# A change to a kernel

A Trainium2 kernel in Tile for eight cores. Each change is traced through the code before it is run; then its result is given, and at the end why.

## The inputs

From the reference program:

~~~python
kernel_name = 'mk_adaln_ffn_d1_seqx_r4_18b7fc'
~~~

The reference program's inputs, by name, type and shape, before any split over the cores:

~~~text
x: bfloat16 [64, 64, 1024]
cond_128: bfloat16 [64, 128]
L0_cond_W0: bfloat16 [128, 128]
L0_cond_b0: bfloat16 [128]
L0_cond_W1: bfloat16 [128, 128]
L0_cond_b1: bfloat16 [128]
L0_cond_W2: bfloat16 [128, 8]
L0_cond_b2: bfloat16 [8]
L0_cond_weight: bfloat16 [8, 64, 64, 1]
L0_cond_bias_k: bfloat16 [8, 64]
L0_ffn_w_gate: bfloat16 [2752, 1024]
L0_ffn_w_up: bfloat16 [2752, 1024]
L0_ffn_w_down: bfloat16 [1024, 2752]
~~~

## The kernel

This version passes the check below. Parts that the changes do not touch are left out, as marked.

~~~python
import concourse.bass as bass
import concourse.tile as tile
from concourse import mybir
from concourse.libnrt import PhysicalAddress, get_dma_mask_from_physical, logical_to_physical_core_id
BF = mybir.dt.bfloat16
F32 = mybir.dt.float32
U16 = mybir.dt.uint16
OP = mybir.AluOpType
AF = mybir.ActivationFunctionType
AX = mybir.AxisListType
ET = mybir.EngineType
PS = bass.MemoryType.PSUM
GROUPS = [list(range(8))]
I_DIM = 2752
NEL = I_DIM * 1024
EPS = 1e-5
KB = 1024
def input_shard_spec():
    eight = ("core_a", "core_b", "hbm")
    return {
        "x": (eight, None),
        "cond_128": (eight, None),
        "L0_ffn_w_gate": (eight, None),
        "L0_ffn_w_up": (eight, None),
    }
def kernel(tc: tile.TileContext, ins: dict, outs: list) -> None:
    nc = tc.nc
    out = outs[0]
    x, cond = ins["x"], ins["cond_128"]
    w_gate, w_up, w_down = ins["L0_ffn_w_gate"], ins["L0_ffn_w_up"], ins["L0_ffn_w_down"]
    with (
        tc.tile_pool(name="keep", bufs=1) as keep,
        tc.tile_pool(name="big", bufs=1) as big,
        tc.tile_pool(name="psgu", bufs=2, space=PS) as psgu,
        tc.tile_pool(name="pstr", bufs=3, space=PS) as pstr,
        tc.tile_pool(name="pssm", bufs=1, space=PS) as pssm,
        tc.tile_pool(name="dram", bufs=1, space=bass.MemoryType.DRAM) as dram,
        tc.manual_schedule(engines={ET.PE, ET.DVE, ET.Activation, ET.SP, ET.Pool}),
    ):
        inter = keep.tile([128, 22, 512], BF, name="inter")
        x_sb = keep.tile([128, 4, 1024], BF, name="x_sb")
        identb = keep.tile([128, 128], BF, name="identb")
        thr = keep.tile([128, 2], F32, name="thr")
        thrd = keep.tile([128, 2], F32, name="thrd")
        scal = keep.tile([128, 4], F32, name="scal")
        sumg_all = keep.tile([128, 8, 4], BF, name="sumg_all")
        meet_all = keep.tile([1, 8, 2], F32, name="meet_all")
        met = keep.tile([1, 16], F32, name="met")
        sumd_all = keep.tile([128, 8, 8], BF, name="sumd_all")
        OFF_D = 64 * KB + 22528
        OFF_K = 138 * KB + 512
        OFF_S = 167 * KB + 512
        stD = big.tile([128, 22, 128], BF, name="stD", offset=OFF_S)
        hT = big.tile([128, 8, 512], BF, name="hT", offset=OFF_K)
        stA = [big.tile([128, 2, 8, 128], BF, name=f"stA{t}", offset=OFF_K + (8 + 4 * t) * KB) for t in range(2)]
        gts = [big.tile([128, 2, 512], BF, name=f"gt{i}", offset=OFF_K + (16 + 2 * i) * KB) for i in range(3)]
        uqs = [big.tile([128, 2, 512], BF, name=f"uq{i}", offset=OFF_K + (22 + 2 * i) * KB) for i in range(2)]
        stR = big.tile([128, 2, 8, 88], BF, name="stR", offset=OFF_K + 26 * KB)
        Ag = [big.tile([128, 8, 1, 4, 128], BF, name=f"Ag{i}", offset=8 * KB * i) for i in range(2)]
        Au = big.tile([128, 8, 1, 8, 128], BF, name="Au", offset=16 * KB)
        A1 = big.tile([128, 8, 2, 8, 128], BF, name="A1", offset=32 * KB)
        R1 = big.tile([128, 8, 2, 8, 88], BF, name="R1", offset=64 * KB)
        off = OFF_D
        def early(shape, dt, name):
            nonlocal off
            t = big.tile(shape, dt, name=name, offset=off)
            n = 1
            for s in shape[1:]:
                n *= s
            n *= 4 if dt == F32 else 2
            off += (n + 31) // 32 * 32
            return t
        natD = early([128, I_DIM], BF, "natD")
        natDr = early([128, 704], BF, "natDr")
        abd = early([128, 688], BF, "abd")
# ... lines 76 to 80 left out
        natDt = big.tile([128, 22, 4, 32], BF, name="natDt", offset=off)
# ... lines 82 to 106 left out
        OFF_W = 108 * KB
        Tt = big.tile([128, 4, 4, 256], BF, name="Tt", offset=OFF_W)
        Sb = [big.tile([128, 4, 4, 128], BF, name=f"Sb{i}", offset=OFF_W + 8 * KB + 4 * KB * i) for i in range(3)]
        Fb = [
            [big.tile([128, 256], F32, name=f"F{i}{v}", offset=OFF_W + 20 * KB + 4 * KB * i + KB * v) for v in range(4)]
            for i in range(2)
        ]
        def allgather(cc, k, dst, src, pat):
            inc = cc.remote_dma_broadcast_einops(dst[:], src[:], remote_sem=cc.sems[k], repeat=pat)
            cc.wait_inc(cc.sems[k], inc, acquire=[dst[:]])
        def quant(ap, n, th):
            nc.vector.tensor_scalar(out=ta[:, 0:n], in0=ap, scalar1=-1.0, scalar2=th, op0=OP.mult, op1=OP.is_gt)
            nc.vector.tensor_scalar(out=tb[:, 0:n], in0=ap, scalar1=th, scalar2=None, op0=OP.is_gt)
            nc.vector.tensor_tensor(out=ap, in0=tb[:, 0:n], in1=ta[:, 0:n], op=OP.subtract)
        def transposes(blocks, pt=None, o=0):
            if pt is None:
                pt = pstr.tile([128, 1024], BF, name="tr")
            for ap, kk, wd in blocks:
                nc.tensor.transpose(pt[0:wd, o : o + kk], ap, identb[0:kk, 0:kk])
                o += kk
            return pt
        def own_transposes(nat, t, k0=0, k1=8, pt=None):
            return transposes([(nat[:, t, k * 128 : k * 128 + 128], 128, 128) for k in range(k0, k1)], pt, k0 * 128)
        def rest_transposes(j):
            rst = rstU if j else rstG
            return transposes([(rst[:, k * 128 : k * 128 + 128], 88, 128) for k in range(8)])
        nab = 0
        def absb(src, p, n, dst=None):
            nonlocal nab
            if dst is None:
                dst = ab[nab]
                nab += 1
            nc.vector.tensor_scalar(
                out=dst[0:p, 0:n].bitcast(U16), in0=src.bitcast(U16), scalar1=0x7FFF, scalar2=None, op0=OP.bitwise_and
            )
            return dst
        def colsum(out_ap, src, p, n, first, last):
            cs = [(o, min(128, n - o)) for o in range(0, n, 128)]
            cs.insert(1, cs.pop())
            for i, (o, w) in enumerate(cs):
                nc.tensor.matmul(
                    out_ap[0:w],
                    lhsT=src[0:p, o : o + w],
                    rhs=oneb[0:p, :],
                    start=first and i == 0,
                    stop=last and i == len(cs) - 1,
                )
        with (
            tc.collective(
                replica_groups=GROUPS, shared_outs=[sumg_all[:], Ag[0][:], Ag[1][:], Au[:], A1[:], R1[:], sumd_all[:]], sems=7
            ) as cc,
        ):
            def col(ap):
                return ap.rearrange("(p o) -> p o", o=1)
            nc.vector.memset(warm[:], 0.0)
            nc.vector.memset(ones1[:], 1.0)
            wn = lambda w: w[0:256, :].rearrange("(t p) h -> p t h", p=128)
            nc.sync.dma_start(out=natG[:, 0, :], in_=wn(w_gate)[:, 0, :])
            nc.scalar.dma_start(out=condn[:], in_=cond[:, :])
            nc.sync.dma_start(out=W0b[:], in_=ins["L0_cond_W0"][:, :])
            nc.scalar.dma_start(out=bcol[:, 0:1], in_=col(ins["L0_cond_b0"][:]))
            nc.scalar.dma_start(out=bcol[:, 1:2], in_=col(ins["L0_cond_b1"][:]))
            nc.scalar.activation(out=gel[:], in_=ones1[:], func=AF.Gelu)
            nc.sync.dma_start(out=W1b[:], in_=ins["L0_cond_W1"][:, :])
            nc.sync.dma_start(out=natG[:, 1, :], in_=wn(w_gate)[:, 1, :])
            nc.sync.dma_start(out=b2b[:], in_=ins["L0_cond_b2"][:].rearrange("(o k) -> o k", o=1))
            nc.sync.dma_start(out=rstG[:], in_=w_gate[256:344, :])
            for t in range(2):
                nc.sync.dma_start(out=natU[:, t, :], in_=wn(w_up)[:, t, :])
            nc.sync.dma_start(out=rstU[:], in_=w_up[256:344, :])
            wsrc = ins["L0_cond_weight"][:, :, :, :].rearrange("k o i u -> (k o) (i u)").rearrange("(c p) i -> p c i", p=128)
            nc.sync.dma_start(out=wk[:], in_=wsrc)
            nc.sync.dma_start(out=bk[:], in_=ins["L0_cond_bias_k"][:, :])
            xsrc = x[:, :, :].rearrange("b i h -> (b i) h").rearrange("(m p) h -> p m h", p=128)
            for q in range(2):
                nc.sync.dma_start(out=x_sb[:, :, q * 512 : q * 512 + 512], in_=xsrc[:, :, q * 512 : q * 512 + 512])
            nc.gpsimd.dma_start(out=W2b[:], in_=ins["L0_cond_W2"][:, :])
            nc.gpsimd.memset(identf[:], 0.0)
            nc.gpsimd.affine_select(
                out=identf[:], in_=identf[:], compare_op=OP.not_equal, fill=1.0, base=0, pattern=[[-1, 128]], channel_multiplier=1
            )
            pid_dve = nc.vector.partition_id()
            nc.vector.memset(oneb[:], 1.0)
            nc.vector.memset(oned[:], 1.0)
            nc.vector.memset(row0[:], 0.0)
            for e in range(2):
                nc.vector.memset(row0[64 * e : 64 * e + 1, :], 1.0)
            nc.vector.tensor_copy(out=identb[:], in_=identf[:])
            nc.vector.tensor_add(out=id2[:], in0=identf[:, 0:64], in1=identf[:, 64:128])
            nc.gpsimd.tensor_copy(out=id2e[:], in_=id2[:].unsqueeze(2).broadcast_to([128, 64, 8]))
            pid_pe = nc.tensor.partition_id()
            pwm = psgu.tile([128, 512], F32, name="pg")
            def busy(n, w=512):
                for _ in range(n):
                    nc.tensor.matmul(pwm[:, 0:w], lhsT=warm[:, 0:128], rhs=warm[:, 0:w], start=True, stop=True)
            W1 = early([128, 128], F32, "W1")
            W2 = early([128, 8], F32, "W2")
# ... lines 204 to 208 left out
            pc = pssm.tile([128, 8], BF, name="sm")
# ... lines 210 to 213 left out
            p0 = pssm.tile([128, 8], F32, name="sm")
# ... lines 215 to 220 left out
            p1 = pssm.tile([128, 8], F32, name="sm")
# ... lines 222 to 227 left out
            p2 = pssm.tile([8, 8], F32, name="sm")
# ... lines 229 to 241 left out
            pq = psgu.tile([128, 2], F32, name="pu")
# ... lines 243 to 251 left out
            pa = pssm.tile([128, 5, 8], F32, name="sm")
# ... lines 253 to 266 left out
            Rc = early([128, 4, 64, 8], BF, "Rc")
            def rc(eng, c, b1=8):
                eng.tensor_tensor(
                    out=Rc[:, c, :, 0:b1],
                    in0=id2e[:, :, 0:b1],
                    in1=attb[:, c, 0:b1].unsqueeze(1).broadcast_to([128, 64, b1]),
                    op=OP.mult,
                )
# ... lines 275 to 284 left out
            ptu1 = own_transposes(natU, 1)
            colsum(pq[:, 1:2], aU1, 128, 1024, False, False)
            colsum(pq[:, 1:2], aUr, 88, 1024, False, True)
            for dst in (acc[:], acc2[:, 0:2]):
                nc.scalar.activation(out=dst, in_=pq[:], func=AF.Copy, scale=0.5 / NEL, bias=0.5 * EPS / 1024)
            nc.gpsimd.tensor_tensor(out=acc2[:, 2:4], in0=acc[:], in1=acc2[:, 0:2], op=OP.subtract)
            allgather(cc, 0, sumg_all, acc2, "R p f -> S p R f")
            pbB = psgu.tile([128, 512], F32, name="pg")
            for b in range(8):
                nc.tensor.matmul(
                    pbB[:, b * 64 : b * 64 + 64],
                    lhsT=attT[:, b : b + 1].broadcast_to([8, 128]),
                    rhs=bk[:],
                    start=b == 0,
                    stop=b == 7,
                )
            agbB = early([128, 512], BF, "agbB")
            nc.scalar.copy(out=agbB[:], in_=pbB[:])
            nc.vector.tensor_copy(out=stR[:, 0, :, :], in_=ptr[0][:, 0:704].rearrange("p (a b) -> p a b", a=8))
            pid_pool = nc.gpsimd.partition_id()
            for n in range(2):
                row = nc.gpsimd.snap(pid_pool * 64 + n * 512)
                nc.gpsimd.dma_start(out=natD[64 * n : 64 * n + 64, :], in_=w_down[bass.ds(row, 64), :])
            pw = [psgu.tile([128, 4, 64], F32, name="pu"), pssm.tile([128, 4, 64], F32, name="sm")]
            order = (0, 2, 1, 3)
            for i, c in enumerate(order):
                for e in range(2):
                    nc.tensor.matmul(
                        pw[e][64 * e : 64 * e + 64, :, :],
                        lhsT=wk[:, c, :],
                        rhs=Rc[:, c, :, :].rearrange("p o (m e) -> p e m o", e=2)[:, e, :, :],
                        start=i == 0,
                        stop=i == 3,
                    )
            ptr.append(rest_transposes(1))
            nc.scalar.copy(out=aw[0:64, :, :], in_=pw[0][0:64, :, :])
            nc.scalar.copy(out=stA[0][:, 1, :, :], in_=ptu0[:].rearrange("p (a b) -> p a b", a=8))
            nc.vector.tensor_copy(out=aw[64:128, :, :], in_=pw[1][64:128, :, :])
            halves = [(t, j, k0) for t in range(2) for j in range(2) for k0 in (0, 4)]
            def cmp(i, buf, sign):
                if i < 8:
                    t, j, k0 = halves[i]
                    nc.vector.tensor_scalar(
                        out=buf[:, i % 2 * 512 : i % 2 * 512 + 512],
                        in0=stA[t][:, j, k0 : k0 + 4, :].rearrange("p a b -> p (a b)"),
                        scalar1=sign,
                        scalar2=thr[:, j : j + 1],
                        op0=OP.mult,
                        op1=OP.is_gt,
                    )
# ... lines 335 to 354 left out
            def hmat(q, on_act):
                if q == 3:
                    ph = [pool.tile([128, 2, 4, 64], F32, name=n) for pool, n in ((pstr, "tr"), (pssm, "sm"))]
                else:
                    ph = [psgu.tile([128, 2, 4, 64], F32, name=n) for n in ("pg", "pu")]
# ... lines 360 to 380 left out
                def evacuate(on, kks=(0, 1)):
                    for e in range(2):
# ... lines 383 to 386 left out
                        for kk in kks:
# ... lines 388 to 391 left out
                            else:
                                nc.vector.tensor_tensor(
                                    out=dst[:, kk, :, :], in0=ph[e][:, kk, :, :], in1=agv[:, :, e, :], op=OP.add
                                )
                return evacuate
            ACT, DVE, MIX = (True, True), (False, False), (False, True)
# ... lines 398 to 400 left out
            psb = pssm.tile([128, 32], F32, name="sm")
            nc.tensor.matmul(psb[:], lhsT=oneb[:].broadcast_to([128, 128]), rhs=sumg_all[:].rearrange("p r f -> p (r f)"), start=True, stop=True)
            nc.vector.tensor_reduce(out=thr[:], in_=psb[:].rearrange("p (x f) -> p f x", f=2), axis=AX.X, op=OP.add)
            ev(nc.vector, (1,))
            hmat(1, (ACT, ACT))(nc.scalar)
# ... lines 406 to 408 left out
            B21, B22 = (hT[:, 4:8, n * 256 : n * 256 + 256] for n in range(2))
            sub = lambda eng, o, x0, x1: eng.tensor_tensor(out=o, in0=x0, in1=x1, op=OP.subtract)
            ev = hmat(3, (ACT, MIX))
            own_quant(0)
            allgather(cc, 1, Ag[0], stA[0][:, 0:1, 0:4, :], "R p a b c -> S p R a b c")
            own_quant(1, lambda: ev(nc.vector))
            ev(nc.scalar)
            nc.scalar.copy(out=stA[1][:, 1, :, :], in_=ptu1[:].rearrange("p (a b) -> p a b", a=8))
            nc.scalar.copy(out=stR[:, 1, :, :], in_=ptr[1][:, 0:704].rearrange("p (a b) -> p a b", a=8))
            allgather(cc, 6, Ag[1], stA[0][:, 0:1, 4:8, :], "R p a b c -> S p R a b c")
            for k in (0, 2):
                sub(nc.gpsimd, T1[:, k : k + 2], B12[:, k : k + 2], B11[:, k : k + 2])
            own_quant(2)
            own_quant(3)
            allgather(cc, 2, Au, stA[0][:, 1:2, :, :], "R p a b c -> S p R a b c")
            for k in (0, 2):
                sub(nc.gpsimd, T3[:, k : k + 2], B22[:, k : k + 2], B12[:, k : k + 2])
            hTf = [hT[:, k, :] for k in range(8)]
            def gate(lg):
                pg = psgu.tile([128, 512], F32, name="pg")
                for k in range(8):
                    nc.tensor.matmul(pg[:], lhsT=lg(k), rhs=hTf[k], start=k == 0, stop=k == 7)
                gs = keep.tile([128, 512], BF, name="gs", bufs=2)
                nc.scalar.copy(out=gs[:], in_=pg[:])
                return gs
            def up(lu):
                pu = psgu.tile([128, 512], F32, name="pu")
                for k in range(8):
                    nc.tensor.matmul(pu[:], lhsT=lu(k), rhs=hTf[k], start=k == 0, stop=k == 7)
                return pu
            def glu(dst, pu, gs):
                nc.vector.tensor_tensor(out=dst, in0=pu[:], in1=gs[:], op=OP.mult)
            def own_glu(t, pu, gs):
                us = keep.tile([128, 512], BF, name="us")
                nc.scalar.copy(out=us[:], in_=pu[:])
                nc.gpsimd.tensor_tensor(out=own_dst(t), in0=us[:], in1=gs[:], op=OP.mult)
            def own_dst(t):
                sv = nc.gpsimd.snap(pid_pool % 8)
                return inter[:, bass.ds(sv * 2 + t, 1), :].rearrange("p a b -> p (a b)")
            gs0 = gate(lambda k: stA[0][:, 0, k, :])
            pu0 = up(lambda k: stA[0][:, 1, k, :])
            own_glu(0, pu0, gs0)
            nc.vector.memset(stD[64:128, 21, :], 0.0)
            nc.gpsimd.memset(inter[64:128, 21, :], 0.0)
            own_quant(4)
            own_quant(5)
            own_quant(6)
            own_quant(7)
            allgather(cc, 3, A1, stA[1], "R p a b c -> S p R a b c")
            sub(nc.vector, T2, B22, T1)
            gs1 = gate(lambda k: stA[1][:, 0, k, :])
            def rest_quant(j):
                quant(stR[:, j, :, :].rearrange("p a b -> p (a b)"), 704, thr[:, j : j + 1])
                if j:
                    allgather(cc, 4, R1, stR, "R p a b c -> S p R a b c")
            def down_blocks(i):
                if i < 4:
                    nc.vector.transpose(
                        out=natDt[:, 4 * i : 4 * i + 4, :, :].rearrange("p (r u) q o -> p r (u q o)", u=2),
                        in_=natD[:].rearrange("p (r i) -> p r i", r=8)[:, 2 * i : 2 * i + 2, 0:256],
                    )
                else:
                    nc.vector.transpose(
                        out=natDt[:, 16:22, :, :].rearrange("p c q o -> p (c q o)")[:, 0:704], in_=natDr[:]
                    )
            def down_move():
                for pb in range(4):
                    for q in range(4):
                        c = 22 if q < 2 else 21
                        nc.sync.dma_start(
                            out=stD[32 * q : 32 * q + 32, 0:c, 32 * pb : 32 * pb + 32],
                            in_=natDt[32 * pb : 32 * pb + 32, 0:c, q, :],
                        )
            def down_abs(i):
                cols = slice(i * 688, i * 688 + 688)
                nc.scalar.activation(out=abd[:], in_=natD[:, cols], func=AF.Abs, accum_out=accd[:, i : i + 1])
            def down_exchange():
                nc.gpsimd.tensor_copy(out=sumd_mine[:, 0:4], in_=accd[:])
                nc.gpsimd.tensor_tensor(out=sumd_mine[:, 4:8], in0=accd[:], in1=sumd_mine[:, 0:4], op=OP.subtract)
                allgather(cc, 5, sumd_all, sumd_mine, "R p f -> S p R f")
            def down_scale():
                psb2 = pssm.tile([128, 64], F32, name="sm")
# ... lines 491 to 496 left out
                )
                nc.vector.tensor_reduce(out=thrd[:, 1:2], in_=psb2[:], axis=AX.X, op=OP.add)
                nc.vector.tensor_scalar(
                    out=thrd[:, 0:1], in0=thrd[:, 1:2], scalar1=0.5 / NEL, scalar2=0.5 * EPS, op0=OP.mult, op1=OP.add
                )
            def down_quant(c0, c1):
                quant(stD[:, c0:c1, :].rearrange("p a b -> p (a b)"), (c1 - c0) * 128, thrd[:, 0:1])
            def scales():
                ts = nc.vector.tensor_scalar
                ts(out=scal[:, 0:2], in0=thr[:, 0:2], scalar1=2.0, scalar2=-EPS, op0=OP.mult, op1=OP.add)
                ts(out=scal[:, 2:3], in0=thrd[:, 0:1], scalar1=2.0, scalar2=-EPS, op0=OP.mult, op1=OP.add)
                nc.vector.tensor_tensor(out=scal[:, 3:4], in0=scal[:, 0:1], in1=scal[:, 1:2], op=OP.mult)
                nc.vector.tensor_tensor(out=scal[:, 3:4], in0=scal[:, 3:4], in1=scal[:, 2:3], op=OP.mult)
            R2 = big.tile([128, 8, 1408], BF, name="R2", offset=0)
            def relayout(eng, k, j):
                cp = eng.copy if eng is nc.scalar else eng.tensor_copy
                if j == 0:
                    cp(out=R2[:, k, 0:704].rearrange("p (r i) -> p r i", r=8), in_=R1[:, :, 0, k, :])
                else:
                    cp(out=R2[:, k, 768:1384].rearrange("p (r i) -> p r i", r=7), in_=R1[:, 0:7, 1, k, :])
            def relayout_last(i):
                if i == 0:
                    nc.gpsimd.tensor_copy(out=R2[:, :, 1384:1408], in_=R1[:, 7, 1, :, 0:24])
                else:
                    nc.gpsimd.tensor_copy(out=R2[:, :, 704:768], in_=R1[:, 7, 1, :, 24:88])
            ids = {}
            def ident(eng, pid, j):
                if (eng, j) not in ids:
                    ids[eng, j] = eng.snap((pid + j) % 8)
                return ids[eng, j]
            class Task:
                def __init__(self, up_, blocks=None, r2=None, gt=None, dst=None, after=None):
                    self.a, self.after = None, after
                    self.up, self.blocks, self.r2, self.gt, self.dst = up_, blocks, r2, gt, dst
                def lw(self, i, k):
                    if self.r2 is not None:
                        return R2[:, k, self.r2[i] : self.r2[i] + 128]
                    buf, j, q = self.blocks[i]
                    if j is None:
                        return buf(slice(k, k + 1)).rearrange("p a b -> p (a b)")
                    sp = ident(nc.tensor, pid_pe, j)
                    if isinstance(buf, list):
                        buf, k = buf[k // 4], k % 4
                    return buf[:, bass.ds(sp, 1), q, k, :].rearrange("p a b -> p (a b)")
                def A(self, eng, pid, i, h):
                    if self.r2 is not None:
                        return R2[:, 4 * h : 4 * h + 4, self.r2[i] : self.r2[i] + 128]
                    buf, j, q = self.blocks[i]
                    if j is None:
                        return buf(slice(4 * h, 4 * h + 4))
                    sv = ident(eng, pid, j)
                    if isinstance(buf, list):
                        buf, h = buf[h], 0
                    return buf[:, bass.ds(sv, 1), q, 4 * h : 4 * h + 4, :].rearrange("p a k b -> p (a k) b")
            tasks = []
            def add_pair(gb, ub, dst, at=None):
                gt = keep.tile([128, 2, 512], BF, name="gt", bufs=3) if False else None
                g = Task(False, *gb)
                u = Task(True, *ub, gt=g, dst=dst)
                return g, u
            def slot_dst(j, t):
                def f(eng, pid, c0, c1):
                    sv = ident(eng, pid, j)
                    return inter[:, bass.ds(sv * 2 + t, 1), c0:c1].rearrange("p a b -> p (a b)")
                return f
            def fix_dst(c):
                return lambda eng, pid, c0, c1: inter[:, c, c0:c1]
            r2_at = lambda i: (i * 128, i * 128 + 128)
            prs = []
# ... lines 566 to 582 left out
            def mixed_after(t):
                gm = keep.tile([128, 512], BF, name="us")
                nc.gpsimd.tensor_tensor(out=own_dst(1), in0=t.q[:, 0, :], in1=gs1[:], op=OP.mult)
                nc.scalar.copy(out=gm[0:64, :], in_=t.q[64:128, 1, :])
                nc.gpsimd.tensor_tensor(out=inter[0:64, 21, :], in0=t.q[0:64, 1, :], in1=gm[0:64, :], op=OP.mult)
# ... lines 588 to 592 left out
            def prep(n):
                if n >= len(tasks):
                    return
                t = tasks[n]
                S = t.S = Sb[n % 3]
                S1, S2, S3, S4 = (S[:, i, :, :] for i in range(4))
                v, g = (nc.vector, pid_dve), (nc.gpsimd, pid_pool)
                sub(nc.gpsimd, S3, t.A(*g, 0, 0), t.A(*g, 1, 0))
                nc.vector.tensor_tensor(out=S1, in0=t.A(*v, 1, 0), in1=t.A(*v, 1, 1), op=OP.add)
                sub(nc.vector, S2, S1, t.A(*v, 0, 0))
                sub(nc.vector, S4, t.A(*v, 0, 1), S2)
            rl = [(k, j) for k in range(8) for j in range(2)]
            sides = []
            def side():
                if sides:
                    relayout(nc.scalar, *sides.pop(0))
            def prod(ps, lw, rhs, start=False):
                for k in range(4):
                    nc.tensor.matmul(
                        ps[:], lhsT=lw(k), rhs=rhs[:, k, :], start=start and k == 0, stop=k == 3, skip_group_check=not start
                    )
            def gated(t, i):
                nc.gpsimd.tensor_tensor(
                    out=t.dst[i](nc.gpsimd, pid_pool, 0, 512), in0=t.q[:, i, :], in1=t.gt.q[:, i, :], op=OP.mult
                )
            def finish(t):
                prod(t.b, lambda k: t.lw(1, 4 + k), T4)
                p1 = t.F[0]
                add = lambda o, x0, x1: nc.vector.tensor_tensor(out=o, in0=x0, in1=x1, op=OP.add)
                add(t.q[:, 1, 0:256], t.b[:], p1[:])
                if t.up:
                    gated(t, 1)
                if t.after:
                    t.after(t)
            nq = [0, 0]
            def first(n):
                t = tasks[n]
                t.a = pstr.tile([128, 256], F32, name="tr") if n == 1 else psgu.tile([128, 256], F32, name="pg")
                t.F = Fb[n % 2]
                prod(t.a, lambda k: t.lw(0, k), B11, start=True)
                nc.scalar.copy(out=t.F[0][:], in_=t.a[:])
            def run(n):
                t = tasks[n]
                S = t.S
                sw = lambda i: lambda k: S[:, i, k, :]
                add = lambda o, x0, x1: nc.vector.tensor_tensor(out=o, in0=x0, in1=x1, op=OP.add)
                if t.a is None:
                    first(n)
                a = t.a
                c = psgu.tile([128, 256], F32, name="pu")
                t.q = (uqs[nq[1] % 2] if t.up else gts[nq[0] % 3])
                nq[t.up] += 1
                p1, p5, V, Q = t.F
                def P3():
                    prod(a, lambda k: t.lw(0, 4 + k), B21)
                    nc.scalar.copy(out=t.q[:, 0, 0:256], in_=a[:])
                def P5():
                    prod(c, sw(0), T1, start=True)
                    nc.scalar.copy(out=p5[:], in_=c[:])
                    side()
                if n == 0:
                    first(1)
                    P3()
                    P5()
                t.b = pstr.tile([128, 256], F32, name="tr")
                side()
                prod(t.b, sw(1), T2, start=True)
                add(V[:], t.b[:], p1[:])
                if n:
                    P5()
                nc.gpsimd.tensor_tensor(out=Q[:], in0=p1[:], in1=p5[:], op=OP.add)
                if n not in (0, 1, 4):
                    prep(n + 2)
                if n == 1:
                    prep(2)
                if n:
                    P3()
                    finish(tasks[n - 1])
                prod(c, sw(3), B22)
                add(t.q[:, 0, 256:512], c[:], V[:])
                if t.up:
                    gated(t, 0)
                side()
                side()
                prod(t.b, sw(2), T3)
                add(t.q[:, 1, 256:512], t.b[:], Q[:])
                if n == 0:
                    sub(nc.vector, T4, B21, T2)
                if n in (1, 4):
                    prep(n + 2)
            prep(0)
            prep(1)
            def step(n):
                run(n)
                if n == 1:
                    nc.gpsimd.tensor_copy(
                        out=natDr[:].rearrange("p (r i) -> p r i", r=8),
                        in_=natD[:].rearrange("p (r i) -> p r i", r=8)[:, :, 256:344],
                    )
                if n in (2, 3):
                    rest_quant(n - 2)
                if n < 4:
                    down_abs(n)
                for i, at_ in enumerate((1, 4, 5, 5, 6)):
                    if n == at_:
                        down_blocks(i)
# ... lines 699 to 704 left out
                    down_move()
                if 10 <= n < 13:
                    c = (0, 8, 15, 22)
                    down_quant(c[n - 10], c[n - 9])
                if n == 7:
                    sides.extend(rl)
                if n in (8, 10):
                    relayout_last(n // 10)
            for n in range(13):
                step(n)
        D = big.tile([128, 8, 22, 128], BF, name="D", offset=64 * KB)
        Sd = big.tile([128, 4, 11, 256], BF, name="Sd", offset=22 * KB)
        Td = [
            big.tile([128, 8, 11, 64], BF, name=f"Td{i}", offset=at * KB) for i, at in enumerate((44, 0, 116, 11))
        ]
        p3a, xv, xpa, p1a = (big.tile([128, 512], F32, name=f"dn{i}", offset=(108 + 2 * i) * KB) for i in range(4))
        p1s = [p1a, big.tile([128, 512], F32, name="p1b", offset=56 * KB)]
        p3s = [p3a, big.tile([128, 512], F32, name="p3b", offset=60 * KB)]
        xps = [xpa, big.tile([128, 512], F32, name="xpb", offset=114 * KB)]
        bs = [big.tile([128, 512], F32, name=f"bs{m}", offset=(110 - 2 * m) * KB) for m in range(2)]
        Tj = [big.tile([128, 4, 5, 64], BF, name=f"Tj{i}", offset=at) for i, at in enumerate((60 * KB, 11 * KB, 135 * KB + 512, 14 * KB))]
        Sj = [big.tile([128, 5, 128], BF, name=f"Sj{i}", offset=OFF_K + 24 * KB + 1280 * i) for i in range(4)]
        Yj = big.tile([128, 4, 64], BF, name="Yj", offset=62 * KB + 512)
        p1j, p5j, Vj, Qj = (
            big.tile([128, 256], F32, name=f"fj{i}", offset=at) for i, at in enumerate((112 * KB, 58 * KB, 59 * KB, 55 * KB))
        )
        o = big.tile([128, 4, 1024], BF, name="o", offset=127 * KB + 512)
        dst = out[:, :, :].rearrange("b i h -> (b i) h").rearrange("(r m p) h -> m p r h", r=8, p=128)
        half = [(0, 256), (256, 256)]
        parts = [[(0, 512)], half]
        pieces = [(0, 0, 0, 512), (1, 0, 0, 512), (0, 1, 0, 512), (2, 1, 0, 512), (2, 0, 0, 512)]
        for mm, n in ((1, 1), (3, 1), (3, 0)):
            pieces += [(mm, n, c0, w) for c0, w in half]
        at = {i: OFF_K + 8 * KB * (i - 2) for i in range(2, 5)}
        at.update({i: (64 + 4 * (i - 5)) * KB for i in range(5, 11)})
        allo = {}
        def landing(i0, i1, more=()):
            for i in range(i0, i1):
                w = pieces[i][3]
                if i in at:
                    allo[i] = big.tile([128, 8, w], BF, name=f"allo{i}", offset=at[i])
                else:
                    allo[i] = dram.tile([128, 8, w], BF, name=f"allo{i}")
            return tc.collective(
                replica_groups=GROUPS, shared_outs=[allo[i][:] for i in range(i0, i1)] + [t[:] for t in more], sems=i1 - i0 + len(more)
            )
        with (
            tc.collective(replica_groups=GROUPS, shared_outs=[D[:]], sems=1) as cc,
        ):
            allgather(cc, 0, D, stD, "R p a b -> S p R a b")
            def down_S(c0, c1):
                S1, S2, S3, S4 = (Sd[:, i, c0:c1, :] for i in range(4))
                A11, A21 = (inter[:, c0:c1, i * 256 : i * 256 + 256] for i in range(2))
                A12, A22 = (inter[:, 11 + c0 : 11 + c1, i * 256 : i * 256 + 256] for i in range(2))
                nc.vector.tensor_tensor(out=S1, in0=A21, in1=A22, op=OP.add)
                sub(nc.vector, S2, S1, A11)
                sub(nc.vector, S3, A11, A21)
                sub(nc.vector, S4, A12, S2)
            J11, J12 = (D[:, 4 * n : 4 * n + 4, 11:16, 0:64] for n in range(2))
            J21, J22 = (D[:, 4 * n : 4 * n + 4, 16:21, 0:64] for n in range(2))
            Tj1, Tj2, Tj3, Tj4 = (t[:] for t in Tj)
            for n in range(13, 20):
                run(n)
                if 15 <= n < 19:
                    down_S(*((0, 1), (1, 2), (2, 4), (4, 6))[n - 15])
            sub(nc.gpsimd, Tj1, J12, J11)
            p1_first = psgu.tile([128, 512], F32, name="pg")
            def P1_chunks(c0, c1):
                for c in range(c0, c1):
                    nc.tensor.matmul(
                        p1_first[:], lhsT=inter[:, c, 0:128], rhs=D[:, :, c, 0:64], start=c == 0, stop=c == 10
                    )
            P1_chunks(0, 4)
            finish(tasks[-1])
            P1_chunks(4, 11)
            sub(nc.gpsimd, Tj3, J22, J12)
            X11, X21 = (inter[:, 11:16, t : t + 128] for t in (0, 128))
            X12, X22 = (inter[:, 16:21, t : t + 128] for t in (0, 128))
            Sj1, Sj2, Sj3, Sj4 = (t[:] for t in Sj)
            sub(nc.gpsimd, Yj[:], D[:, 0:4, 21, 0:64], D[:, 4:8, 21, 0:64])
            B11, B12 = (D[:, :, 0:11, 64 * n : 64 * n + 64] for n in range(2))
            B21, B22 = (D[:, :, 11:22, 64 * n : 64 * n + 64] for n in range(2))
            T1, T2, T3, T4 = (t[:] for t in Td)
            e11, e12 = (stD[:, 0:11, 64 * n : 64 * n + 64] for n in range(2))
            e21, e22 = (stD[:, 11:22, 64 * n : 64 * n + 64] for n in range(2))
            sub(nc.vector, e11, e12, e11)
            sub(nc.vector, e12, e22, e12)
            sub(nc.vector, e22, e22, e11)
            sub(nc.vector, e21, e21, e22)
            own_T = (e11, e22, e12, e21)
            q = tasks[-1].q
            nc.vector.tensor_tensor(out=inter[:, 20, :], in0=q[:, 1, :], in1=q[:, 0, :], op=OP.mult)
            nc.vector.tensor_tensor(out=Sj1, in0=X21, in1=X22, op=OP.add)
            sub(nc.vector, Sj2, Sj1, X11)
            sub(nc.vector, Sj3, X11, X21)
            sub(nc.vector, Sj4, X12, Sj2)
            sub(nc.vector, Tj2, J22, Tj1)
            sub(nc.vector, Tj4, J21, Tj2)
        with landing(0, 5, (meet_all, *Td)) as cc:
            inc_T = {}
            for i in (1, 0, 2, 3):
                inc_T[i] = cc.remote_dma_broadcast_einops(
                    Td[i][:], own_T[i], remote_sem=cc.sems[6 + i], repeat="R p a b -> S p R a b"
                )
            def arrived(i):
                cc.wait_inc(cc.sems[6 + i], inc_T[i], acquire=[Td[i][:]])
            cc_of = [(cc, i) for i in range(5)]
            def dprod(ps, lw, rhs, c0, w, start=False):
                s0 = c0 // 64
                for c in range(11):
                    nc.tensor.matmul(
                        ps[:],
                        lhsT=lw(c),
                        rhs=rhs[:, s0 : s0 + w // 64, c, :],
                        start=start and c == 0,
                        stop=c == 10,
                        skip_group_check=not start,
                    )
            def scaled_add(x, y, out_):
                nc.vector.scalar_tensor_tensor(
                    out=out_, in0=x, scalar=scal[:, 3:4], in1=y, op0=OP.mult, op1=OP.add
                )
            sent = 0
            def send(*parts_):
                m, n, c0, w = pieces[sent]
                o0 = n * 512 + c0
                for ps, base in parts_:
                    scaled_add(ps, base, o[:, m, o0 : o0 + w // len(parts_)])
                    o0 += w // len(parts_)
                sent_from_o()
            def sent_from_o():
                nonlocal sent
                m, n, c0, w = pieces[sent]
                cols = slice(n * 512 + c0, n * 512 + c0 + w)
                nc.scalar.dma_start(out=dst[m, :, 0, cols], in_=o[:, m, cols])
                cc_, i = cc_of[sent]
                send_to_rank0(tc, cc_, cc_.sems[i], allo[sent], o[:, m, cols], dst[m, :, 1:8, cols])
                sent += 1
            xs = lambda mm, n, c0, w: x_sb[:, mm, n * 512 + c0 : n * 512 + c0 + w]
            def A(m, i, h):
                t0 = i * 256 + m * 128
                return lambda c: inter[:, 11 * h + c, t0 : t0 + 128]
            def S(m, i):
                return lambda c: Sd[:, i, c, m * 128 : m * 128 + 128]
            banks = {}
            def P1(m):
                a = psgu.tile([128, 512], F32, name=("pg", "pu")[m]) if m else p1_first
                if m:
                    dprod(a, A(m, 0, 0), B11, 0, 512, start=True)
                nc.scalar.copy(out=p1s[m][:], in_=a[:])
            def jprod(ps, X, Y, start=False):
                for c in range(5):
                    nc.tensor.matmul(
                        ps[:], lhsT=X[:, c, :], rhs=Y[:, :, c, :], start=start and c == 0, stop=c == 4, skip_group_check=not start
                    )
            def jlast(ps, m, Y):
                t0 = m * 128
                nc.tensor.matmul(ps[:], lhsT=inter[:, 21, t0 : t0 + 128], rhs=Y, start=False, stop=True, skip_group_check=True)
            def P2():
                L0, L1 = (D[:, 4 * n : 4 * n + 4, 21, 0:64] for n in range(2))
                lo, hi = slice(0, 256), slice(256, 512)
                a = psgu.tile([128, 256], F32, name="pg")
                c = psgu.tile([128, 256], F32, name="pu")
                b = pstr.tile([128, 256], F32, name="tr")
                jprod(a, X11, J11, start=True)
                nc.scalar.copy(out=p1j[:], in_=a[:])
                jprod(b, Sj2, Tj2, start=True)
                nc.vector.tensor_tensor(out=Vj[:], in0=b[:], in1=p1j[:], op=OP.add)
                scaled_add(Vj[:], bs[0][:, hi], bs[0][:, hi])
                jprod(c, Sj1, Tj1, start=True)
                nc.scalar.copy(out=p5j[:], in_=c[:])
                scaled_add(p1j[:], bs[1][:, lo], bs[1][:, lo])
                down_S(6, 8)
                jprod(a, X12, J21)
                jlast(a, 0, L0)
                jprod(c, Sj4, J22)
                jlast(c, 0, L1)
                send((a[:], bs[0][:, lo]), (c[:], bs[0][:, hi]))
                nc.vector.tensor_tensor(out=Qj[:], in0=p1j[:], in1=p5j[:], op=OP.add)
                scaled_add(Qj[:], bs[1][:, hi], bs[1][:, hi])
                jprod(b, Sj3, Tj3)
                jlast(b, 1, L1)
                down_S(8, 11)
                scaled_add(b[:], bs[1][:, hi], o[:, 1, hi])
                return b
            def P2_end(b):
                lo, hi = slice(0, 256), slice(256, 512)
                jprod(b, X22, Tj4)
                jlast(b, 1, Yj[:])
                scaled_add(b[:], bs[1][:, lo], o[:, 1, lo])
                sent_from_o()
            def P3(m, ps=None):
                for c0, w in ps or parts[m]:
                    banks["c", m, c0] = psgu.tile([128, w], F32, name=("pu", "pg")[m])
                    dprod(banks["c", m, c0], S(m, 3), B22, c0, w, start=True)
            def minus_P3(m):
                p1, p3, xp = p1s[m], p3s[m], xps[m]
                scaled_add(p1[:], xs(m + 2, 0, 0, 512), xp[:])
                for c0, w in parts[m]:
                    f = slice(c0, c0 + w)
                    nc.vector.tensor_tensor(out=p3[:, f], in0=p1[:, f], in1=banks["c", m, c0][:], op=OP.subtract)
                for c0, w in parts[m]:
                    f = slice(c0, c0 + w)
                    scaled_add(p3[:, f], xs(m + 2, 1, c0, w), p3[:, f])
            def P6(m):
                for c0, w in parts[m]:
                    f = slice(c0, c0 + w)
                    banks["b", m, c0] = b = pstr.tile([128, w], F32, name="tr")
                    dprod(b, S(m, 1), T2, c0, w, start=True)
                    nc.vector.tensor_tensor(out=xv[:, f], in0=b[:], in1=p1s[m][:, f], op=OP.add)
                    scaled_add(xv[:, f], xs(m, 1, c0, w), xv[:, f])
            def P5(m):
                for c0, w in parts[m]:
                    f = slice(c0, c0 + w)
                    dprod(banks["c", m, c0], S(m, 0), T1, c0, w)
                    send((banks["c", m, c0][:], xv[:, f]))
                    scaled_add(banks["c", m, c0][:], p3s[m][:, f], p3s[m][:, f])
            def P7(m):
                for c0, w in parts[m]:
                    dprod(banks["b", m, c0], S(m, 2), T3, c0, w)
                    send((banks["b", m, c0][:], p3s[m][:, c0 : c0 + w]))
            def P4(m):
                for c0, w in parts[m]:
                    dprod(banks["b", m, c0], A(m, 1, 1), T4, c0, w)
                    send((banks["b", m, c0][:], xps[m][:, c0 : c0 + w]))
            P1(0)
            P1(1)
            for m in range(2):
                scaled_add(p1s[m][:], xs(m, 0, 0, 512), bs[m][:])
            b = P2()
            P3(0)
            P2_end(b)
            inc = cc.remote_dma_broadcast_einops(
                meet_all[:], thr[0:1, :], remote_sem=cc.sems[5], repeat="R p f -> S p R f"
            )
            cc.wait_inc(cc.sems[5], inc, acquire=[meet_all[:]])
            nc.gpsimd.tensor_copy(out=met[:], in_=meet_all[:].rearrange("p r f -> p (r f)"))
            minus_P3(0)
            P3(1, half[:1])
            arrived(1)
            P6(0)
            arrived(0)
            P5(0)
            arrived(2)
            P7(0)
            P3(1, half[1:])
            minus_P3(1)
            arrived(3)
            P4(0)
            P6(1)
        with landing(5, 11) as cc:
            cc_of += [(cc, i) for i in range(6)]
            P5(1)
            P7(1)
            P4(1)
def send_to_rank0(tc, cc, sem, allo, src, dst):
    for arm in tc.SwitchCoreId([ET.Pool, ET.SP], n=256):
        node = arm.node_id_4 & 1
# ... lines 963 to 966 left out
        if r == 0:
            cc.wait_entry_barrier(synchronizes=[allo[:]])
            cc.wait_inc(sem, sum(bin(k).count("1") for k in masks[1:]), acquire=[allo[:]])
            tc.nc.sync.dma_start(out=dst, in_=allo[:, 1:8, :])
        else:
            pa = PhysicalAddress.from_phys(phys[0])
            cc.remote_dma(
                allo[:, r, :], src, remote_sem=sem, pid=pa.pnc, routing_id=pa.rid, dma_engine_mask=masks[r]
            )
~~~

## The check

Each version is built for the chip and then run in the instruction-level simulator with its race detector on. The run must end, and the outputs must be finite and agree with the reference within bounds. A version can fail by a data race, a semaphore race, a deadlock, NaN or inf, wrong values, a read of memory that it has not written, or a refusal by the build. The simulator fills memory that was never written with NaN and refuses most reads of bytes that still belong to an earlier tile. Tile gives a tile its slot at its first write; tiles of one tag take their slots in the order in which the code first writes them, while other ready work may be reordered; a deadlock over slots is found when the kernel is built. The race detector takes semaphore waits and drains, with what follows from them, as order. Queue order serves between TensorE's matmuls and transposes, except in the row-tile case below; on another engine it does not order a compute instruction's write after an earlier compute instruction's read, whatever the distance. It also counts as data races, when nothing orders them, two engines on one PSUM bank and 32-partition quadrant, reads included; two matmuls from different row tiles of one tiling mode into one bank and quadrant; and two Pool instructions in which different Q7 cores both read or both write the same 16 partitions, the cores being counted from each operand's start partition. A wait on an engine's compute instruction covers its earlier compute instructions. Most reads of SBUF or PSUM bytes last written under another tensor's name are refused, padding included.

## Change 1, to the kernel above

~~~diff
--- before.py
+++ after.py
@@ -180,6 +180,8 @@
             xsrc = x[:, :, :].rearrange("b i h -> (b i) h").rearrange("(m p) h -> p m h", p=128)
             for q in range(2):
                 nc.sync.dma_start(out=x_sb[:, :, q * 512 : q * 512 + 512], in_=xsrc[:, :, q * 512 : q * 512 + 512])
+            pid_sp = nc.sync.partition_id()
+            rows_sp = [nc.sync.snap(pid_sp * 64 + n * 512) for n in range(2)]
             nc.gpsimd.dma_start(out=W2b[:], in_=ins["L0_cond_W2"][:, :])
             nc.gpsimd.memset(identf[:], 0.0)
             nc.gpsimd.affine_select(
@@ -302,9 +304,9 @@
             nc.scalar.copy(out=agbB[:], in_=pbB[:])
             nc.vector.tensor_copy(out=stR[:, 0, :, :], in_=ptr[0][:, 0:704].rearrange("p (a b) -> p a b", a=8))
             pid_pool = nc.gpsimd.partition_id()
+            nc.gpsimd.memset(natD[:, 0:1], 0.0)
             for n in range(2):
-                row = nc.gpsimd.snap(pid_pool * 64 + n * 512)
-                nc.gpsimd.dma_start(out=natD[64 * n : 64 * n + 64, :], in_=w_down[bass.ds(row, 64), :])
+                nc.sync.dma_start(out=natD[64 * n : 64 * n + 64, :], in_=w_down[bass.ds(rows_sp[n], 64), :])
             pw = [psgu.tile([128, 4, 64], F32, name="pu"), pssm.tile([128, 4, 64], F32, name="sm")]
             order = (0, 2, 1, 3)
             for i, c in enumerate(order):
@@ -752,22 +754,30 @@
             tc.collective(replica_groups=GROUPS, shared_outs=[D[:]], sems=1) as cc,
         ):
             allgather(cc, 0, D, stD, "R p a b -> S p R a b")
-            def down_S(c0, c1):
+            def down_S(c0, c1, eng=nc.vector):
                 S1, S2, S3, S4 = (Sd[:, i, c0:c1, :] for i in range(4))
                 A11, A21 = (inter[:, c0:c1, i * 256 : i * 256 + 256] for i in range(2))
                 A12, A22 = (inter[:, 11 + c0 : 11 + c1, i * 256 : i * 256 + 256] for i in range(2))
-                nc.vector.tensor_tensor(out=S1, in0=A21, in1=A22, op=OP.add)
-                sub(nc.vector, S2, S1, A11)
-                sub(nc.vector, S3, A11, A21)
-                sub(nc.vector, S4, A12, S2)
+                eng.tensor_tensor(out=S1, in0=A21, in1=A22, op=OP.add)
+                sub(eng, S2, S1, A11)
+                sub(eng, S4, A12, S2)
+                sub(eng, S3, A11, A21)
             J11, J12 = (D[:, 4 * n : 4 * n + 4, 11:16, 0:64] for n in range(2))
             J21, J22 = (D[:, 4 * n : 4 * n + 4, 16:21, 0:64] for n in range(2))
             Tj1, Tj2, Tj3, Tj4 = (t[:] for t in Tj)
+            e11, e12 = (stD[:, 0:11, 64 * n : 64 * n + 64] for n in range(2))
+            e21, e22 = (stD[:, 11:22, 64 * n : 64 * n + 64] for n in range(2))
             for n in range(13, 20):
                 run(n)
-                if 15 <= n < 19:
-                    down_S(*((0, 1), (1, 2), (2, 4), (4, 6))[n - 15])
-            sub(nc.gpsimd, Tj1, J12, J11)
+                if 15 <= n < 18:
+                    down_S(*((0, 1), (1, 2), (2, 4))[n - 15])
+                if n == 17:
+                    sub(nc.vector, e11, e12, e11)
+                    sub(nc.vector, e12, e22, e12)
+                if n == 18:
+                    sub(nc.vector, e22, e22, e11)
+                    sub(nc.vector, e21, e21, e22)
+            sub(nc.vector, Tj1, J12, J11)
             p1_first = psgu.tile([128, 512], F32, name="pg")
             def P1_chunks(c0, c1):
                 for c in range(c0, c1):
@@ -777,20 +787,15 @@
             P1_chunks(0, 4)
             finish(tasks[-1])
             P1_chunks(4, 11)
-            sub(nc.gpsimd, Tj3, J22, J12)
+            sub(nc.vector, Tj3, J22, J12)
+            down_S(4, 8, nc.gpsimd)
             X11, X21 = (inter[:, 11:16, t : t + 128] for t in (0, 128))
             X12, X22 = (inter[:, 16:21, t : t + 128] for t in (0, 128))
             Sj1, Sj2, Sj3, Sj4 = (t[:] for t in Sj)
-            sub(nc.gpsimd, Yj[:], D[:, 0:4, 21, 0:64], D[:, 4:8, 21, 0:64])
+            sub(nc.vector, Yj[:], D[:, 0:4, 21, 0:64], D[:, 4:8, 21, 0:64])
             B11, B12 = (D[:, :, 0:11, 64 * n : 64 * n + 64] for n in range(2))
             B21, B22 = (D[:, :, 11:22, 64 * n : 64 * n + 64] for n in range(2))
             T1, T2, T3, T4 = (t[:] for t in Td)
-            e11, e12 = (stD[:, 0:11, 64 * n : 64 * n + 64] for n in range(2))
-            e21, e22 = (stD[:, 11:22, 64 * n : 64 * n + 64] for n in range(2))
-            sub(nc.vector, e11, e12, e11)
-            sub(nc.vector, e12, e22, e12)
-            sub(nc.vector, e22, e22, e11)
-            sub(nc.vector, e21, e21, e22)
             own_T = (e11, e22, e12, e21)
             q = tasks[-1].q
             nc.vector.tensor_tensor(out=inter[:, 20, :], in0=q[:, 1, :], in1=q[:, 0, :], op=OP.mult)
@@ -801,11 +806,15 @@
             sub(nc.vector, Tj2, J22, Tj1)
             sub(nc.vector, Tj4, J21, Tj2)
         with landing(0, 5, (meet_all, *Td)) as cc:
+            inc = cc.remote_dma_broadcast_einops(
+                meet_all[:], thr[0:1, :], remote_sem=cc.sems[5], repeat="R p f -> S p R f"
+            )
             inc_T = {}
             for i in (1, 0, 2, 3):
                 inc_T[i] = cc.remote_dma_broadcast_einops(
                     Td[i][:], own_T[i], remote_sem=cc.sems[6 + i], repeat="R p a b -> S p R a b"
                 )
+            down_S(8, 11, nc.gpsimd)
             def arrived(i):
                 cc.wait_inc(cc.sems[6 + i], inc_T[i], acquire=[Td[i][:]])
             cc_of = [(cc, i) for i in range(5)]
@@ -874,7 +883,6 @@
                 jprod(c, Sj1, Tj1, start=True)
                 nc.scalar.copy(out=p5j[:], in_=c[:])
                 scaled_add(p1j[:], bs[1][:, lo], bs[1][:, lo])
-                down_S(6, 8)
                 jprod(a, X12, J21)
                 jlast(a, 0, L0)
                 jprod(c, Sj4, J22)
@@ -884,7 +892,6 @@
                 scaled_add(Qj[:], bs[1][:, hi], bs[1][:, hi])
                 jprod(b, Sj3, Tj3)
                 jlast(b, 1, L1)
-                down_S(8, 11)
                 scaled_add(b[:], bs[1][:, hi], o[:, 1, hi])
                 return b
             def P2_end(b):
@@ -934,9 +941,6 @@
             b = P2()
             P3(0)
             P2_end(b)
-            inc = cc.remote_dma_broadcast_einops(
-                meet_all[:], thr[0:1, :], remote_sem=cc.sems[5], repeat="R p f -> S p R f"
-            )
             cc.wait_inc(cc.sems[5], inc, acquire=[meet_all[:]])
             nc.gpsimd.tensor_copy(out=met[:], in_=meet_all[:].rearrange("p r f -> p (r f)"))
             minus_P3(0)
~~~

### Trace

1. The diff, hunk by hunk.
 - SP gets `pid_sp` and two snapped rows `rows_sp`.
 - Pool gets `memset(natD[:, 0:1], 0.0)`. The two `natD` loads move from Pool to SP.
 - `down_S` gains an `eng` argument, and S4 now precedes S3. The `e11..e22` views move ahead of the loop, and their in-place subtractions on `stD` move into it, at n = 17 and 18.
 - `down_S(4, 6)` leaves n = 18. `Tj1`, `Tj3` and `Yj` go from Pool to DVE. `down_S(4, 8, nc.gpsimd)` follows `finish`.
 - In `landing(0, 5, ...)` the `meet_all` broadcast comes first, then the four Td broadcasts, then `down_S(8, 11, nc.gpsimd)`.
 - `down_S(6, 8)` and `down_S(8, 11)` leave `P2`. The late `meet_all` broadcast goes, and its `wait_inc` stays.

2. `natD` rows: on core 7 the rows are 7*64 = 448 and 448 + 512 = 960, so 64 rows end at 1024. These are the old values. The memset covers column 0 of all 128 partitions, and both DMAs then write all 128 partitions. This is a tracked write after write between Pool and SP. SP is a legal HWDGE issuer, with no cast and no transpose. SP is held until the memset, and its earlier loads have already been issued. Nothing the memset needs comes from a later SP instruction in the printed lines.

3. `down_S` reorder: S4 = A12 - S2 needs S2, which is written just before it, and S3 = A11 - A21 needs neither. The values are unchanged. On Pool every operand is bf16 in SBUF and starts at partition 0, so each Q7 core reads only its own 16 partitions. The Trainium skill's warning about stale reads across cores needs partitions that a different core wrote, which is not the case here.

4. Coverage of `Sd`: (0,1), (1,2), (2,4) on DVE, then (4,8) and (8,11) on Pool, give chunks 0 to 10 once each. (4,8) reads `inter` 4..7 and 15..18. (8,11) reads 8..10 and 19..21, and it comes after `inter[:, 20, :]` is written on DVE. Every read keeps its place after the writes that feed it.

5. `stD` in place: could the n = 17 subtraction overwrite bytes that `allgather(cc, 0, D, stD, ...)` still sends? The order of the four subtractions is preserved, giving T1 = e12-e11, T3 = e22-e12, T2 = e22-T1 and T4 = e21-T2. The read of `stD` by the broadcast is a tracked access, so DVE waits for it. That broadcast needs only the peers' entry into the D collective, which precedes n = 13. No loop arises here.

6. `Tj1` on DVE before `finish(tasks[-1])`: DVE now waits for D before the add in `finish`. D depends on work before n = 13 on every core, and PE's `P1_chunks(0, 4)` already waited for D at this point. The add is delayed only.

7. Placements in the landing.
 - `Td` is at (44, 0, 116, 11) KB, each 8*11*64*2 = 11264 bytes = 11 KB. `Td[3]` therefore holds 11..22 KB.
 - `Tj` pieces take 4*5*64*2 = 2560 bytes. `Tj2` is at 11..13.5 KB and `Tj4` at 14..16.5 KB. Both lie inside `Td[3]`.
 - `Tj2` is read by `jprod(b, Sj2, Tj2, start=True)` in `P2`, and `Tj4` by `jprod(b, X22, Tj4)` in `P2_end`. Both run inside this collective.
 - So no peer may write `Td[3]` on a core until that core's PE has passed `P2_end`. The ready signal for `Td[3]` must follow it; otherwise a read of `Tj4` would meet bytes of another tile.

8. What must precede `P2_end` on PE? The code runs `b = P2()`, `P3(0)`, `P2_end(b)`. `P3(0)` calls `dprod(..., S(m, 3), B22, ...)` with c from 0 to 10, reading `Sd[:, 3, c, 0:128]`. PE needs S4 for chunks 8, 9 and 10 before it can reach the `Tj4` product. `tc.manual_schedule` lists `ET.PE`, so PE keeps the written order, and MATMULs start and complete in program order, as the Trainium skill's TensorE page states, so `P2_end` cannot pass a stalled `P3(0)`.
 - Before the change, DVE wrote those chunks inside `P2`, behind DVE and PE work only.
 - Now Pool writes them in `down_S(8, 11, nc.gpsimd)`, traced after the broadcasts, `i = 3` included.

9. Can Pool pass the `i = 3` broadcast before its destination is free? `tc.manual_schedule` lists `ET.Pool`, so Pool keeps the written order. `send_to_rank0` switches over `[ET.Pool, ET.SP]`: its rank-0 arm issues on `nc.sync`, and the other arms call `cc.remote_dma`, which points to Pool as the issuer of remote DMAs. The DMA page of the Trainium skill says that DMA engines do not wait on semaphores and that the wait sits on the issuing sequencer before dispatch. If Pool issues the `Td[3]` broadcast, Pool stands at it until every peer's `Td[3]` is ready. The resulting chain is:
 - Pool at broadcast 3 waits for the peers' `Td[3]` to be ready;
 - a peer's readiness waits for its `P2_end`, which reads `Tj4`;
 - that peer's `P2_end` waits for its `P3(0)` at c = 8;
 - `P3(0)` waits for `down_S(8, 11)` on that peer's Pool;
 - that Pool stands at its own broadcast 3.

 All eight cores run the same code, so the cycle closes. With one ready signal for the whole collective, Pool would stop at the `meet_all` broadcast already, and the cycle is the same.

10. Could the old version have had this cycle? There Pool had no work between the broadcasts and `P2_end` that PE, ACT or DVE needed: `down_S(6, 8)` and `down_S(8, 11)` were on DVE, and the sends only consume `o`. A stopped Pool was harmless. The removed lines are what kept the chain open.

11. `meet_all` moved: `thr[0:1, :]` was written long before, `sems[5]` is still its own semaphore (0..4 for pieces, 6..9 for Td), and the wait remains before `met`. There is one increment set and one wait, so no semaphore race shows.

12. Weighing: data, coverage and semaphores close. The cycle in steps 7 to 10 holds on every schedule if the broadcast's wait for readiness stands on Pool's queue. The issuer is not printed for the einops form; the arms of `send_to_rank0` support Pool. If another engine issued it, nothing else found would fail. The forecast is a deadlock.

Verdict before the run: it deadlocks (chance of passing: 32 in 100).

### Result

The version deadlocked.

~~~text
concourse.bass_interp.DeadlockException: Deadlock detected!
Tile Td3_1266 (needed by I-1649, InstRemoteDMABroadcastHostgenTriggerAnt from kernel.py::808) is waiting for a slot of tag 'offset=11264 bytes=11264 bufs=1 align_bytes=32' of pool 'big' (bufs=1); live tiles on the bytes of that tag's free slots: Tj3_1279.
If tiles on the same bytes must be live at the same time, give one of them other bytes, for example with offset= or a larger ring window.
Core 0, ins I-1650, InstRegisterAlu from kernel.py::808 deadlocked waiting for instruction I-1649, InstRemoteDMABroadcastHostgenTriggerAnt from kernel.py::808 to start in instruction I-1650
Core 0, ins I-1651, InstRemoteDMABroadcastHostgenTriggerAnt from kernel.py::809 deadlocked waiting for instruction I-1649, InstRemoteDMABroadcastHostgenTriggerAnt from kernel.py::808 to complete in instruction I-1651
Core 0, ins I-1651, InstRemoteDMABroadcastHostgenTriggerAnt from kernel.py::809 deadlocked waiting for instruction I-1650, InstRegisterAlu from kernel.py::808 to start in instruction I-1651
Core 0, ins I-1652, InstRemoteDMABroadcastHostgenTriggerAnt from kernel.py::814 deadlocked waiting for instruction I-1649, InstRemoteDMABroadcastHostgenTriggerAnt from kernel.py::808 to complete in instruction I-1652
Core 0, ins I-1652, InstRemoteDMABroadcastHostgenTriggerAnt from kernel.py::814 deadlocked waiting for instruction I-1651, InstRemoteDMABroadcastHostgenTriggerAnt from kernel.py::809 to start in instruction I-1652
Core 0, ins I-1653, InstRemoteDMABroadcastHostgenTriggerAnt from kernel.py::814 deadlocked waiting for instruction I-1649, InstRemoteDMABroadcastHostgenTriggerAnt from kernel.py::808 to complete in instruction I-1653
Core 0, ins I-1653, InstRemoteDMABroadcastHostgenTriggerAnt from kernel.py::814 deadlocked waiting for instruction I-1652, InstRemoteDMABroadcastHostgenTriggerAnt from kernel.py::814 to start in instruction I-1653
Core 0, ins I-1654, Inst
~~~

## Trying a fix

Steps 7 to 10 found this fault: `Td3_1266` (11264 bytes at 11264) meets `Tj3_1279`, which the code calls `Tj4`. I-1649 is already the entry trigger on line 808, ahead of both broadcast lines, so `down_S(8, 11, nc.gpsimd)` must precede `with landing`. The message is cut.

~~~diff
--- before.py
+++ after.py
@@ -806,4 +806,5 @@
             sub(nc.vector, Tj2, J22, Tj1)
             sub(nc.vector, Tj4, J21, Tj2)
+            down_S(8, 11, nc.gpsimd)
         with landing(0, 5, (meet_all, *Td)) as cc:
             inc = cc.remote_dma_broadcast_einops(
@@ -815,5 +816,4 @@
                     Td[i][:], own_T[i], remote_sem=cc.sems[6 + i], repeat="R p a b -> S p R a b"
                 )
-            down_S(8, 11, nc.gpsimd)
             def arrived(i):
                 cc.wait_inc(cc.sems[6 + i], inc_T[i], acquire=[Td[i][:]])
~~~

Pool now writes chunks 8 to 10 of `Sd` before the entry trigger, so PE can finish `P3(0)` and `P2_end` while Pool waits. The call still follows the DVE write of `inter[:, 20, :]`, and no space or count changes. No other Pool result traced inside the landing is needed by `P2_end`. The remaining risk is a second fault that the deadlock hid, in the moved `natD` loads, the earlier `stD` subtractions or the `meet_all` broadcast. A pass is likely. Chance of passing: 80 in 100.

The patched version passed the check.

The pass confirms that the order of `down_S(8, 11, nc.gpsimd)` closed the cycle; the patched version was not run on a chip. The patch cures the fault for the check and keeps the work on Pool. It gives up that Pool work's place behind the sends: the entry and the broadcasts now follow it. "must precede `with landing`" is too strong: the call could return to DVE inside `P2`, undoing that line.

## Why change 1 failed

The deciding rule is that a collective's entry signal needs the slots of its shared outputs, before any broadcast is issued. It comes from the message, read with the line count of the last hunks. Before the change the same bytes overlapped, but DVE wrote those `Sd` chunks inside `P2`, so a held Pool held nothing that PE needed to reach the last read of `Tj4`.

On a chip. The build stops while the instructions are being ordered, so no program exists and nothing reaches a chip.

The trace in hindsight. The forecast was right; steps 7 to 10 decided it. Step 9 is false in its main chain: "Pool at broadcast 3 waits for the peers' `Td[3]` to be ready". What waits first is the entry at `with landing`, for core 0's own slot, and the cycle closes on one core without peers. Step 9's fallback, one ready signal for the collective, is nearer, but it stops Pool at the `meet_all` broadcast, which comes two instructions after the entry. Pool as issuer was inferred from the partly printed `send_to_rank0`. The message prints no engine, but the pass with Pool's `down_S(8, 11)` ahead of the entry fits that inference. Step 8's "behind DVE and PE work only" leaves out ACT, whose copies into `p1j` and `p5j` DVE reads in `P2` before the old `down_S(8, 11)`; the chain does not turn on it.

To carry over. When work moves onto a queue behind a collective's entry, list every tile still live on the bytes of the collective's shared outputs, and check that the last use of each does not depend on the moved work.
